# A change to a kernel

A Trainium2 kernel in raw Bass. Each change is traced through the code before it is run; then its result is given, and at the end why.

## The inputs

From the reference program:

~~~python
kernel_name = 'mk_xattn_ffn_d1_seqx_r4_0f6ec2'
~~~

The reference program's inputs, by name, type and shape:

~~~text
x: float32 [16, 256, 256]
ctx_1024: float32 [16, 256, 256]
L0_ffn_w_gate: float32 [704, 256]
L0_ffn_w_up: float32 [704, 256]
L0_ffn_w_down: float32 [256, 704]
~~~

## The kernel

This version passes the check below. Parts that the changes do not touch are left out, as marked.

~~~python
import concourse.bass as bass
from concourse import mybir
from contextlib import ExitStack
fp32 = mybir.dt.float32
bf16 = mybir.dt.bfloat16
fp32r = mybir.dt.float32r
int32 = mybir.dt.int32
ALU = mybir.AluOpType
ACT = mybir.ActivationFunctionType
AX = mybir.AxisListType
B, S, D = 16, 256, 256
H, DK = 16, 16
QT = S // 128
FI = 704
BLK = 16
TILES = B * QT
NT = 6
FH = FI // 2
HG = 4
NG = H // HG
ENDS = ((0, FH), (FH, FI))
EPS = 1e-5
PROD = 6 * DK
# ... lines 24 to 26 left out
WS = WCOLS // B
LOTS = 8 + NT
ROWS = PROD + 2
RING = 4
IDENTS, CONSTS = 4, 9
AHEAD = 22
LEAD = 3
SCALE, GRID = 1, 0
class Step:
    def __init__(self, first, count, period, i=None):
        self.first, self.count, self.period, self.i = first, count, period, i
    def item(self, off):
        t = self.first + off
        return t if self.i is None else self.i * self.period + t
    def times(self, off, per, more=0):
        t = max(per * (self.first + off) + more, 0)
        return t if self.i is None else self.i * (self.period * per) + t
    def turn(self, off, ring, per=1):
        t = per * ((self.first + off) // ring + 1)
        return t if self.i is None else self.i * (self.period // ring * per) + t
    def slot(self, off, ring):
        return (self.first + off) % ring
    def has(self, off):
        return 0 <= self.first + off < self.count
def steps(eng, body, begin, start, turns, period, end, count):
    for t in range(begin, start):
        body(Step(t, count, period))
    with eng.Fori(0, turns) as i:
        for c in range(period):
            body(Step(start + c, count, period, i))
    for t in range(start + turns * period, end):
        body(Step(t, count, period))
def attention_steps(eng, body, start=1):
    steps(eng, body, -LEAD, start, (B - LEAD - 1) // RING, RING, B - 1, B)
def ffn_steps(eng, body):
    steps(eng, body, 0, 5, (TILES - 10) // 2, 2, TILES + 3, TILES)
def program(nc, x, x_p, ctx_in, ctx_t, wg_in, wu_in, wd_in, out):
# ... lines 64 to 69 left out
    with es:
        def sb(name, shape, dt=fp32):
            return es.enter_context(nc.sbuf_tensor(name, shape, dt))
        def pb(name, shape, dt=fp32):
            return es.enter_context(nc.psum_tensor(name, shape, dt))
        def sem(name):
            return es.enter_context(nc.semaphore(name))
        X1 = sb("X1", [128, TILES * D])
        W = sb("W", [128, WCOLS])
        WN = [W[:, m * NT * D:(m + 1) * NT * D].rearrange("p (r c) -> p r c", c=D) for m in range(2)]
        WD = W[:, 2 * NT * D:].rearrange("p (r c) -> p r c", r=2)
        WC = sb("WC", [128, WS])
        wmax, winv = sb("wmax", [128, WS // BLK]), sb("winv", [128, WS // BLK])
# ... lines 83 to 89 stand in the diff
        KR = sb("KR", [128, 512])
        KP = [sb(f"KP{r}", [128, 3, 512], bf16) for r in range(2)]
        QP = [sb(f"QP{r}", [128, 3, 512], bf16) for r in range(2)]
        stage = es.enter_context(ExitStack())
        def sa(name, shape, dt=fp32):
            return stage.enter_context(nc.sbuf_tensor(name, shape, dt))
        KS, QS = [None] * RING, [None] * RING
        for r in range(RING):
            KS[r], QS[r] = (sa(f"{n}S{r}", [128, H, S], bf16) for n in "KQ")
        stage.close()
        WH = [sa(f"WH{m}", [128, 2, FI], fp32r) for m in range(2)]
        WL = [sa(f"WL{m}", [128, 2, FI], fp32r) for m in range(2)]
        WDH, WDL = (sa(f"WD{n}", [128, NT, D], fp32r) for n in "HL")
        XH, XL = ([sa(f"X{n}{r}", [128, 2, 128], fp32r) for r in range(2)] for n in "HL")
        HN = [sa(f"HN{r}", [128, FI]) for r in range(2)]
        HQ = [sa(f"HQ{r}", [128, NT * 128]) for r in range(2)]
        HH, HL = ([sa(f"H{n}{r}", [128, NT, 128], fp32r) for r in range(2)] for n in "HL")
        stage.close()
        shared = sb("shared", [128, RING * H * S])
        VA = [sb(f"VA{r}", [128, QT, H, 32]) for r in range(2)]
        P = [sb(f"P{r}", [128, HG, QT, S]) for r in range(2)]
        OT = [sb(f"OT{r}", [128, NG, S]) for r in range(2)]
        stats = sb("stats", [128, QT, 6])
        mv = sb("mv", [128, QT, 2])
        ve = [sb(f"ve{r}", [128, QT]) for r in range(2)]
        rstd = [sb(f"rstd{r}", [128, QT]) for r in range(2)]
        nmean, qbias = sb("nmean", [128, QT]), [sb(f"qbias{r}", [128, QT]) for r in range(2)]
        MF = [sb(f"MF{r}", [128, QT, H]) for r in range(2)]
        MP = [sb(f"MP{r}", [128, QT, 2, H], bf16) for r in range(2)]
        MT = [sb(f"MT{r}", [2 * H, S], bf16) for r in range(2)]
        rden = sb("rden", [128, H])
        onrm = [sb(f"onrm{q}", [128, H, DK]) for q in range(QT)]
        fstats, fmv0, xmax0 = sb("fstats", [128, 6]), sb("fmv0", [128, 2]), sb("xmax0", [128, D // BLK])
        hmax_end = sb("hmax_end", [128, FI // BLK])
        fve, frstd = ([sb(f"{n}{r}", [128, 2]) for r in range(2)] for n in ("fve", "frstd"))
        fneg, fbias = ([sb(f"{n}{r}", [128, 1]) for r in range(2)] for n in ("fneg", "fbias"))
        xscale, xinv = ([sb(f"{n}{r}", [128, D // BLK]) for r in range(2)] for n in ("xscale", "xinv"))
        hscale, hinv = ([sb(f"{n}{r}", [128, FI // BLK]) for r in range(2)] for n in ("hscale", "hinv"))
        XN, XQ, OB = ([sb(f"{n}{r}", [128, D]) for r in range(2)] for n in ("XN", "XQ", "OB"))
        SG = [sb(f"SG{r}", [128, FH]) for r in range(2)]
        SC = [pb(f"SC{r}", [128, QT, S]) for r in range(3)]
        MXB = pb("MX", [128, 2, QT, S])
        MX = [MXB[:, r, :, :] for r in range(2)]
        PV = pb("PV", [128, 2, S])
# ... lines 134 to 140 left out
        hmax = bank(SC[1])[:, FH:FH + FI // BLK]
# ... lines 142 to 145 left out
        HSQ, XSQ = SQ[:, 0:FI], SQ[:, FI:FI + D]
        HSQ_END = [G.bitcast(int32), SQ[:, 0:FI - FH]]
        DP_END, HP_END = bank(SC[1])[:, 0:D], [XP.rearrange("p (b c) -> p b c", c=128), TA.rearrange("p (b c) -> p b c", c=128)]
        HP = T[:, :, :].rearrange("p a (b c) -> p (a b) c", c=128)[:, 0:NT, :]
        x_loaded, kt_loaded, qn_loaded, c_loaded = ([sem(f"{n}{r}") for r in range(RING)] for n in
                                                    ("x_loaded", "kt_loaded", "qn_loaded", "c_loaded"))
        stacked = [sem(f"stacked{r}") for r in range(RING)]
        m_stacked = [sem(f"m_stacked{r}") for r in range(2)]
        consts = sem("consts")
        ve_ready, rstd_ready, qbias_ready, qn_ready = (sem(n) for n in ("ve_ready", "rstd_ready", "qbias_ready", "qn_ready"))
        stats_seq, var_ready, k_rest, neg_ready = (sem(n) for n in ("stats_seq", "var_ready", "k_rest", "neg_ready"))
        k_low, q_tr, m_tr, o_tr = sem("k_low"), sem("q_tr"), sem("m_tr"), sem("o_tr")
        k_out, q_out = sem("k_out"), sem("q_out")
        v_ready = sem("v_ready")
        mx_ready, mx_done = sem("mx_ready"), sem("mx_done")
        m_hi, m_parts, mt_ready = sem("m_hi"), sem("m_parts"), sem("mt_ready")
# ... lines 162 to 171 stand in the diff
        f_stats, f_aggr, fve_ready, fneg_ready = (sem(n) for n in ("f_stats", "f_aggr", "fve_ready", "fneg_ready"))
        frstd_ready, fbias_ready = sem("frstd_ready"), sem("fbias_ready")
        xn_ready, x_max, x_lim, x_inv, xm_ready = (sem(n) for n in ("xn_ready", "x_max", "x_lim", "x_inv", "xm_ready"))
        xsq_ready, x_up, x_grid, xq_ready = (sem(n) for n in ("xsq_ready", "x_up", "x_grid", "xq_ready"))
        xp_ready, xh_ready, xsub_ready, xt_ready = (sem(n) for n in ("xp_ready", "xh_ready", "xsub_ready", "xt_ready"))
        gu_ready, silu_done, h_done = sem("gu_ready"), sem("silu_done"), sem("h_done")
        h_max, h_lim, h_inv, hm_ready = (sem(n) for n in ("h_max", "h_lim", "h_inv", "hm_ready"))
        hsq_ready, h_up, h_grid, hq_ready = (sem(n) for n in ("hsq_ready", "h_up", "h_grid", "hq_ready"))
        hp_ready, hh_ready, hsub_ready, ht_ready = (sem(n) for n in ("hp_ready", "hh_ready", "hsub_ready", "ht_ready"))
        down_ready, out_ready = sem("down_ready"), sem("out_ready")
        stored = [sem(f"stored{r}") for r in range(2)]
        passed = sem("passed")
        block = es.enter_context(nc.Block())
        def tiles(b):
            return bass.ds(b * (QT * D), QT * D)
        def gate(eng):
            eng.sem_inc(passed, 1)
        def tile(t):
            return X1[:, bass.ds(t * D, D)]
        def half(z, n):
            lo, hi = ENDS[n]
            return z[:, lo:hi]
        def half_scales(z, n):
            lo, hi = ENDS[n]
            return z[:, lo // BLK:hi // BLK]
# ... lines 197 to 201 left out
        for m in range(2):
            for k in range(2):
                for a in range(2):
                    rs = range(3 * a, 3 * a + 3)
                    cols = slice(384 * a, min(FI, 384 * a + 384))
                    lots.append(((WH[m][:, k, cols], WL[m][:, k, cols]),
                                 [WN[m][0:min(128, FI - 128 * r), r, 128 * k:128 * (k + 1)] for r in rs]))
        for c in range(NT):
            lots.append(((WDH[:, c, :], WDL[:, c, :]), [WD[:, r, 128 * c:128 * (c + 1)] for r in range(2)]))
# ... lines 211 to 215 left out
        def _(sp):
            def load_first(b, r):
                sp.dma_start(QN[r][:, :, :, :, :].rearrange("p q e d a -> p q (e d a)"),
                             xp_d[:, bass.ds(b * QT, QT), :]).then_inc(qn_loaded[r], 16)
                sp.dma_start(KT[r][:, :], t_d[:, bass.ds(b, 1), :].rearrange("p a c -> p (a c)")).then_inc(kt_loaded[r], 16)
            def load_context(b, r):
                sp.dma_start(C[r][:, :, :], c_d[:, bass.ds(b * QT, QT), :]).then_inc(c_loaded[r], 16)
            def load_x(b, r):
                sp.dma_start(X1[:, tiles(b)].rearrange("p (q c) -> p q c", q=QT),
                             x_d[:, bass.ds(b * QT, QT), :]).then_inc(x_loaded[r], 16)
            def stack(dst, parts, order, r):
# ... lines 227 to 240 stand in the diff
            def first_keys(b):
                for n, rows in enumerate(((0, 3, 5), (1, 4))):
                    sp.wait_ge(k_out, 2 * b + n + 1)
                    part(KS[b], KP[b], n, rows, b)
                sp.wait_ge(k_low, b + 1)
                part(KS[b], KP[b], 2, (2,), b)
            def first_queries(b):
                for n, rows in enumerate(((0, 1, 2), (3, 4), (5,))):
                    sp.wait_ge(q_out, 3 * b + n + 1)
# ... lines 250 to 263 stand in the diff
                    gate(sp)
                    load_first(st.item(RING), st.slot(RING, RING))
                if st.first >= 0 and st.has(2):
                    load_context(st.item(2), st.slot(2, RING))
                if st.first >= 0 and st.has(1):
                    load_x(st.item(1), st.slot(1, RING))
                if st.has(LEAD):
                    r = st.slot(LEAD, RING)
                    sp.wait_ge(k_low, st.times(LEAD, 1, 1))
                    gate(sp)
                    sp.wait_ge(sc_ready, st.times(0, H, 1))
                    gate(sp)
                    stack(KS[r], KP[st.slot(LEAD, 2)], (0, 1, 2, 0, 1, 0), r)
                if st.has(1):
                    sp.wait_ge(mt_ready, st.times(1, 1, 1))
                    gate(sp)
                    r = st.slot(1, 2)
                    sp.dma_start(QS[st.slot(1, RING)][PROD:ROWS, :, :].rearrange("d h t -> d (h t)"),
                                 MT[r][:, :]).then_inc(m_stacked[r], 16)
                if st.first == -1:
                    load_first(3, 3)
                if st.has(LEAD):
                    sp.wait_ge(q_out, st.times(LEAD, 3, 3))
                    gate(sp)
                    stack(QS[r_q(st)], QP[st.slot(LEAD, 2)], (0, 0, 0, 1, 1, 2), r_q(st))
# ... lines 289 to 296 stand in the diff
                if st.has(-3):
                    r = st.slot(-3, 2)
                    sp.wait_ge(out_ready, st.times(-3, 1, 1))
# ... lines 300 to 306 stand in the diff
            for r in range(2):
                sp.wait_ge(stored[r], 16 * (TILES // 2))
        @block.gpsimd
        def _(pool):
            nc.gpsimd.memset(ident[:, :], 0.0).then_inc(consts, 1)
            nc.gpsimd.memset(identb[:, :], 0.0).then_inc(consts, 1)
            pool.wait_ge(consts, 2)
            for m in (ident, identb):
# ... lines 315 to 318 left out
            nc.gpsimd.memset(mhalf[:, :], -0.5).then_inc(consts, 1)
            for r, first in enumerate((sc_ready, o_tr)):
                nc.gpsimd.memset(VA[r][:, :, :, DK:DK + 1], 1.0).then_inc(first, 1)
            pool.wait_ge(sc_ready, 1)
            pool.wait_ge(o_tr, 1)
            for r in range(2):
                nc.gpsimd.memset(VA[r][:, :, :, DK + 1:32], 0.0).then_inc(consts, 1)
            pool.wait_ge(consts, CONSTS)
            nc.gpsimd.memset(WN[0][64:128, NT - 1, :], 0.0).then_inc(w_zeroed, 1)
            nc.gpsimd.memset(WN[1][64:128, NT - 1, :], 0.0).then_inc(w_zeroed, 1)
            pool.wait_ge(w_zeroed, 2)
# ... lines 330 to 335 stand in the diff
                    for q in range(QT):
                        xt = X1[:, bass.ds(st.item(-2) * (QT * D) + q * D, D)]
                        pool.wait_ge(o_norm, st.times(-2, QT, q + 1))
                        nc.gpsimd.tensor_tensor(xt, xt, onrm[q][:, :, :].rearrange("p h d -> p (h d)"),
                                                ALU.add).then_inc(x1_ready, 1)
                if st.has(LEAD) and st.first > -LEAD:
                    r, rc = st.slot(LEAD, 2), st.slot(LEAD, RING)
                    pool.wait_ge(k_out, st.times(LEAD, 2, 1))
                    pool.wait_ge(k_low, st.times(LEAD, 1))
                    gate(pool)
# ... lines 346 to 355 stand in the diff
                    nc.gpsimd.tensor_tensor(qbias[r][:, :], nmean[:, :], rstd[r][:, :], ALU.mult).then_inc(qbias_ready, 1)
                    pool.wait_ge(k_rest, st.times(LEAD, 1, 1))
                    pool.wait_ge(k_out, st.times(LEAD, 2, 2))
                    gate(pool)
                    nc.gpsimd.tensor_tensor(KP[r][:, 2, :], KR[:, :], KP[r][:, 1, :], ALU.subtract).then_inc(k_low, 1)
                if st.has(1):
                    r, rc = st.slot(1, 2), st.slot(1, RING)
                    pool.wait_ge(c_loaded[rc], st.turn(1, RING, 16))
                    pool.wait_ge(pv_done, st.times(0, NG))
                    gate(pool)
# ... lines 366 to 371 stand in the diff
                    gate(pool)
                    nc.gpsimd.tensor_tensor(ws, ws, WC[:, :], ALU.add).then_inc(w_grid, 1)
                    pool.wait_ge(w_grid, st.times(GRID, 2, 1))
                    gate(pool)
                    nc.gpsimd.tensor_tensor(ws, ws, WC[:, :], ALU.subtract).then_inc(w_grid, 1)
                    pool.wait_ge(w_grid, st.times(GRID, 2, 2))
                    gate(pool)
                    nc.gpsimd.tensor_tensor(blocks(ws), blocks(ws), each(wscale[st.slot(GRID, 2)][:, :]),
                                            ALU.mult).then_inc(w_done, 1)
                if st.has(SCALE):
                    ws = wslice(st, SCALE)
                    pool.wait_ge(w_seq, st.times(SCALE, 4, 4))
                    gate(pool)
                    nc.gpsimd.tensor_tensor(blocks(ws), blocks(ws), each(winv[:, :]), ALU.mult).then_inc(w_scaled, 1)
            LR = (TILES - 1) % 2
            def scale_end(n):
                pool.wait_ge(h_inv, TILES + n)
                z = blocks(half(HN[LR], n))
                nc.gpsimd.tensor_tensor(z, z, each(half_scales(hinv[LR], n)), ALU.mult).then_inc(hm_ready, 1)
            def quantise_end(n):
                pool.wait_ge(h_grid, TILES + n)
                pool.wait_ge(hp_ready, TILES - 2)
                nc.gpsimd.tensor_tensor(blocks(half(HQ[LR], n)), blocks(half(HN[LR], n)), each(half_scales(hscale[LR], n)),
                                        ALU.mult).then_inc(hq_ready, 1)
            def ffn_step(st):
# ... lines 397 to 401 left out
                if st.has(-1):
                    r = st.slot(-1, 2)
                    pool.wait_ge(h_inv, st.times(-1, 1, 1))
                    nc.gpsimd.tensor_tensor(blocks(HN[r][:, :]), blocks(HN[r][:, :]), each(hinv[r][:, :]),
                                            ALU.mult).then_inc(hm_ready, 1)
                if st.first == TILES - 1:
                    scale_end(0)
                if st.has(4):
# ... lines 410 to 412 left out
                    nc.gpsimd.tensor_tensor(frstd[r][:, :], fve[r][:, :], mhalf[:, :], ALU.pow).then_inc(frstd_ready, 1)
                if st.has(-1):
# ... lines 415 to 417 left out
                    nc.gpsimd.tensor_tensor(blocks(HQ[r][:, 0:FI]), blocks(HN[r][:, :]), each(hscale[r][:, :]),
                                            ALU.mult).then_inc(hq_ready, 1)
                if st.has(3):
                    r = st.slot(3, 2)
                    pool.wait_ge(x_inv, st.times(3, 1, 1))
                    nc.gpsimd.tensor_tensor(blocks(XN[r][:, :]), blocks(XN[r][:, :]), each(xinv[r][:, :]),
                                            ALU.mult).then_inc(xm_ready, 1)
                if st.has(2):
# ... lines 426 to 428 left out
                    nc.gpsimd.tensor_tensor(blocks(XQ[r][:, :]), blocks(XN[r][:, :]), each(xscale[r][:, :]),
                                            ALU.mult).then_inc(xq_ready, 1)
                if st.has(4):
# ... lines 432 to 434 left out
                    nc.gpsimd.tensor_tensor(fbias[r][:, :], fneg[r][:, :], frstd[r][:, 0:1],
                                            ALU.mult).then_inc(fbias_ready, 1)
            steps(pool, attention_step, -LEAD, 2, 2, RING, B - 1, B)
            for t in (-4, -3):
                ffn_step(Step(t, TILES, 2))
            attention_step(Step(B - 1, B, RING))
            for t in (-2, -1):
                ffn_step(Step(t, TILES, 2))
            attention_step(Step(B, B, RING))
            attention_step(Step(B + 1, B, RING))
            pool.wait_ge(sc_ready, B * H + 1)
            for r in range(2):
                nc.gpsimd.memset(HQ[r][:, FI:], 0.0).then_inc(zeroed, 1)
            ffn_steps(pool, ffn_step)
        @block.scalar
        def _(act):
# ... lines 451 to 471 left out
            def maxima_out(st):
# ... lines 473 to 476 left out
                nc.scalar.activation(MT[r][:, :], TA16[0:2 * H, 0:S], ACT.Copy).then_inc(mt_ready, 1)
            def exp(st, g, j):
# ... lines 479 to 481 left out
                act.wait_ge(sc_ready, st.times(0, H, h + 2))
# ... lines 483 to 492 left out
            def first_steps(st, nx):
                key_part(st, 0)
                key_part(st, 1)
                for q in range(QT):
                    normalise(st, q)
                key_part(nx, 0)
                part_out(QP[0], TB, 0, q_tr, q_out, st)
                key_part(nx, 1)
                part_out(QP[0], TB, 1, q_tr, q_out, st)
                part_out(QP[0], TB, 2, q_tr, q_out, st)
                for q in range(QT):
# ... lines 504 to 512 stand in the diff
                    return
                if st.first == 1 - LEAD:
                    return
                for g in range(NG):
                    for j in range(HG):
                        exp(st, g, j)
                        if (g, j) == (0, 2) and st.has(LEAD):
                            key_part(st, 0)
                        if (g, j) == (0, 3) and st.has(GRID):
                            act.wait_ge(w_scaled, st.times(GRID, 1, 1))
                            act.wait_ge(w_grid, st.times(GRID, 2))
                            nc.scalar.activation(WC[:, :], wslice(st, GRID), ACT.Abs, scale=MAGIC).then_inc(w_abs, 1)
                        if (g, j) == (0, 3) and st.has(-1):
                            evacuate(st, -1, 1)
                        if (g, j) == (0, 3) and st.has(LEAD):
                            key_part(st, 1)
# ... lines 529 to 535 stand in the diff
                                part_out(QP[st.slot(LEAD, 2)], TB, n, q_tr, q_out, st)
                        if (g, j) == (2, 3) and st.first >= 0 and st.has(1):
                            maxima_out(st)
                        if (g, j) == (3, 1) and st.has(0):
                            evacuate(st, 0, 0)
                        if st.first == B - 1 and HG * g + j < LOTS:
                            weights_out(HG * g + j)
            def weights_out(n):
# ... lines 544 to 564 left out
            def ffn_step(st):
# ... lines 566 to 576 left out
                if st.has(3):
# ... lines 578 to 580 left out
                    gate(act)
# ... lines 582 to 587 left out
                elif st.has(-1):
# ... lines 589 to 618 left out
                    nc.scalar.activation(XSQ, XN[r][:, :], ACT.Square, scale=CURVE).then_inc(xsq_ready, 1)
            attention_steps(act, attention_step)
            for t in (-4, -3):
                ffn_step(Step(t, TILES, 2))
            attention_step(Step(B - 1, B, RING))
            for t in (-2, -1):
                ffn_step(Step(t, TILES, 2))
            attention_step(Step(B, B, RING))
# ... lines 627 to 633 stand in the diff
            def maximum(st, g, j):
                off, h = divmod(HG * g + j + AHEAD, H)
                if not st.has(off):
                    return
                dve.wait_ge(mx_ready, st.times(off, H, h + 1))
                nc.vector.tensor_reduce(MF[st.slot(off, 2)][:, :, h:h + 1], MX[h % 2][:, :, :], AX.X, ALU.max,
                                        negate=True).then_inc(mx_done, 1)
            def statistics(st):
                rc = st.slot(LEAD, RING)
                dve.wait_ge(qn_loaded[rc], st.turn(LEAD, RING, 16))
                dve.wait_ge(ve_ready, st.times(LEAD, 2))
                for q in range(QT):
                    nc.vector.bn_stats(stats[:, q, :], QN[rc][:, q, :, :, :].rearrange("p e d a -> p (e d a)")).then_inc(stats_seq, 1)
            def aggregate(st):
                for q in range(QT):
                    dve.wait_ge(stats_seq, st.times(LEAD, 4, 2))
                    gate(dve)
                    nc.vector.bn_aggr(mv[:, q, :], stats[:, q, :]).then_inc(stats_seq, 1)
            def maxima_high(st):
                r = st.slot(1, 2)
                dve.wait_ge(mx_done, st.times(1, H, H))
# ... lines 655 to 664 left out
            def output(st, q):
                dve.wait_ge(x1_ready, st.times(-2, QT, q + 1))
                dve.wait_ge(o_den, st.times(-1, 2, q + 1))
                nc.vector.tensor_tensor(onrm[q][:, :, :], heads[:, :, 0:DK],
                                        rden[:, :].unsqueeze(2).to_broadcast([128, H, DK]),
                                        ALU.mult).then_inc(o_norm, 1)
            def limits(amax, scale, inv, sem_, per, first, st, off):
                dve.wait_ge(sem_, st.times(off, per, first))
                nc.vector.tensor_scalar(scale, amax, 1 / 6, TINY, ALU.mult, ALU.max).then_inc(sem_, 1)
                nc.vector.tensor_scalar(inv, amax, UP / 6, TINY * UP, ALU.mult, ALU.max).then_inc(sem_, 1)
            def invert(inv, sem_, per, first, st, off):
                dve.wait_ge(sem_, st.times(off, per, first + 2))
# ... lines 677 to 686 stand in the diff
            def weight_limits(st):
                limits(wmax[:, :], wscale[st.slot(SCALE, 2)][:, :], winv[:, :], w_seq, 4, 1, st, SCALE)
            def weight_inverses(st):
                invert(winv[:, :], w_seq, 4, 1, st, SCALE)
            def round_weights(st):
                dve.wait_ge(w_abs, st.times(GRID, 1, 1))
                nc.vector.tensor_scalar(WC[:, :], WC[:, :], MAGIC * ONE, None, ALU.max).then_inc(w_c, 1)
            def weights_out(n):
                dve.wait_ge(wh_out, n + 1)
                high, low = lots[n][0]
                nc.vector.tensor_tensor(low, w_bank(n)[:, 0:low.shape[1]], high.bitcast(fp32),
                                        ALU.subtract).then_inc(w_out, 1)
# ... lines 699 to 708 stand in the diff
                    return
# ... lines 710 to 719 stand in the diff
                            output(st, 0)
                        if (g, j) == (2, 1) and st.has(1):
                            maxima_high(st)
# ... lines 723 to 734 stand in the diff
            def inner(st, a):
                dve.wait_ge(gu_ready, st.times(0, 4, 2 * a + 2))
                dve.wait_ge(silu_done, st.times(0, 2, a + 1))
                if a == 0:
                    dve.wait_ge(hq_ready, st.times(-1, 1))
                nc.vector.tensor_tensor(HN[st.slot(0, 2)][:, a * FH:(a + 1) * FH], U, SG[a][:, :],
                                        ALU.mult).then_inc(h_done, 1)
            def result(st):
# ... lines 743 to 747 left out
                nc.vector.tensor_tensor(OB[r][:, :], dp, tile(st.item(-3)), ALU.add).then_inc(out_ready, 1)
            def block_limits(amax, scale, inv, done):
                nc.vector.tensor_scalar(scale, amax, -SHIFT / 6, -TINY * SHIFT, ALU.mult, ALU.min).then_inc(done, 1)
                nc.vector.tensor_scalar(inv, amax, UP * SHIFT / 6, TINY * UP * SHIFT, ALU.mult, ALU.max).then_inc(done, 1)
            def round_up(z, square, done):
                nc.vector.scalar_tensor_tensor(z, square, BASE, z, ALU.add, ALU.add).then_inc(done, 1)
            def round_back(z, square, done):
                nc.vector.scalar_tensor_tensor(z, square, BASE, z, ALU.add, ALU.subtract).then_inc(done, 1)
# ... lines 756 to 770 left out
            def ffn_step(st):
# ... lines 772 to 777 left out
                if st.first == 0:
                    dve.wait_ge(pv_out, 2 * B)
                if st.has(4):
                    dve.wait_ge(x1_ready, st.times(4, 1, 1))
                    gate(dve)
# ... lines 783 to 789 left out
                if st.has(4):
                    r = st.slot(4, 2)
                    dve.wait_ge(f_stats, st.times(4, 1, 1))
                    gate(dve)
# ... lines 794 to 796 left out
                    nc.vector.tensor_scalar(fve[r][:, 0:1], mean_var[:, 1:2], EPS, None, ALU.add).then_inc(fve_ready, 1)
# ... lines 798 to 802 left out
                if st.has(4):
                    nc.vector.tensor_scalar(fneg[st.slot(4, 2)][:, :], mean_var[:, 0:1], -1.0, None,
                                            ALU.mult).then_inc(fneg_ready, 1)
# ... lines 806 to 822 left out
                elif st.has(0):
# ... lines 824 to 840 left out
            attention_steps(dve, attention_step)
            for t in (-4, -3):
                ffn_step(Step(t, TILES, 2))
            attention_step(Step(B - 1, B, RING))
            for t in (-2, -1):
                ffn_step(Step(t, TILES, 2))
            attention_step(Step(B, B, RING))
            ffn_steps(dve, ffn_step)
        @block.tensor
        def _(pe):
            def flip(bank, src):
                for e in range(2):
                    for q in range(QT):
                        at = e * S + q * 128
                        last = nc.tensor.matmul(bank[:, at:at + 128], src[:, q, e, :, :].rearrange("p d a -> p (d a)"),
                                                ident[:, :], start=(at == 0), stop=False, is_transpose=True,
# ... lines 857 to 860 left out
            def queries(st, n):
                if n == 0:
                    pe.wait_ge(qn_ready, st.times(LEAD, QT, QT))
                    pe.wait_ge(q_out, st.times(LEAD, 3))
                    flip(TB, QN[st.slot(LEAD, RING)]).then_inc(q_tr, 1)
                else:
                    pe.wait_ge(q_out, st.times(LEAD, 3, n))
                    rest(TB, QP[st.slot(LEAD, 2)][:, n - 1, :], n == 2).then_inc(q_tr, 1)
            def maxima(st):
                pe.wait_ge(m_parts, st.times(1, 1, 1))
                pe.wait_ge(o_norm, st.times(-1, 2, 1))
                for q in range(QT):
                    last = nc.tensor.transpose(TA16[0:2 * H, q * 128:(q + 1) * 128],
# ... lines 874 to 880 left out
                for g in range(NG):
                    last = nc.tensor.transpose(TA[:, g * 128:(g + 1) * 128],
                                               OT[st.slot(-1, 2)][:, g, q * 128:(q + 1) * 128], ident[:, :])
                last.then_inc(o_tr, 1)
            def scores(st, g, j):
                if not st.has(0):
                    return
                h, r = HG * g + j, st.slot(0, RING)
# ... lines 889 to 896 stand in the diff
                                            QS[r][0:ROWS, h, :], start=True, stop=True)
                last.then_inc(sc_ready, 1)
            def max_scores(st, g, j):
                off, h = divmod(HG * g + j + AHEAD, H)
                if not st.has(off):
                    return
                r = st.slot(off, RING)
                if h == 0:
                    pe.wait_ge(stacked[r], st.turn(off, RING, 192))
                pe.wait_ge(mx_done, st.times(off, H, h - 1))
                for q in range(QT):
                    last = nc.tensor.matmul(MX[h % 2][:, q, :], QS[r][0:PROD, h, q * 128:(q + 1) * 128],
                                            KS[r][0:PROD, h, :], start=True, stop=True)
                last.then_inc(mx_ready, 1)
            def values(st, g):
# ... lines 912 to 915 left out
                pe.wait_ge(exp_done, st.times(off, H, HG * (g + 1)))
                if g == 0:
                    pe.wait_ge(v_ready, st.times(off, 1, 1))
                if g % 2 == 0:
                    pe.wait_ge(pv_out, st.times(off, 2, g // 2))
                for k in range(QT):
                    for j in range(HG):
                        last = nc.tensor.matmul(PV[32 * j:32 * (j + 1), g % 2, :], VA[r][:, k, HG * g + j, :],
                                                P[g % 2][:, j, k, :], start=(k == 0), stop=(k == QT - 1))
                last.then_inc(pv_done, 1)
            def transpose_weights(n):
                ends = 2 * NT * D if n < 8 else 2 * NT * D + NT * 128 + 128 * (n - 7)
                pe.wait_ge(w_done, -(-ends // WS))
                if n == 0:
                    pe.wait_ge(mx_done, B * H)
                if n >= 2:
                    pe.wait_ge(w_out, n - 1)
                for j, src in enumerate(lots[n][1]):
# ... lines 934 to 936 left out
            def first_steps(st, nx):
                for n in range(3):
                    queries(st, n)
                for n in range(2):
                    queries(nx, n)
            def attention_step(st):
                if st.first == -LEAD:
                    first_steps(st, Step(1 - LEAD, B, RING))
                    return
                for g in range(NG):
# ... lines 947 to 957 stand in the diff
                            outputs(st, 0)
                        if (g, j) == (3, 1) and st.has(-1):
                            outputs(st, 1)
                        if st.first == B - 1 and HG * g + j < LOTS:
                            transpose_weights(HG * g + j)
                        if (g, j) == ((0, 3), (1, 1), (2, 2), (3, 3))[g]:
                            values(st, g)
            def term(dst, x, w, chunks, first=False, last=False):
                for i, c in enumerate(chunks):
# ... lines 967 to 969 left out
            def inner(st, a, m):
# ... lines 971 to 975 left out
                elif a == 0:
# ... lines 977 to 993 left out
            def transpose_end(n):
# ... lines 995 to 999 left out
                for i, c in enumerate(chunks_end[n]):
                    last = turn(HP_END[n][:, i, :], HQ[LR][:, 128 * c:128 * (c + 1)], i == 0)
                last.then_inc(hp_ready, 1)
            def lows_end(n):
                pe.wait_ge(hh_ready, TILES + n)
                lo, hi = chunks_end[n][0], chunks_end[n][-1] + 1
                low_part(HP_END[n].rearrange("p k t -> p (k t)"),
                         HH[LR][:, lo:hi, :].rearrange("p k t -> p (k t)")).then_inc(hsub_ready, 1)
# ... lines 1008 to 1020 left out
            def ffn_step(st):
# ... lines 1022 to 1024 left out
                if st.has(-2):
                    r = st.slot(-2, 2)
                    pe.wait_ge(hq_ready, st.times(-2, 1, 1))
                    if st.first == 2:
                        pe.wait_ge(zeroed, 2)
                        pe.wait_ge(o_norm, QT * B)
# ... lines 1031 to 1036 left out
                if st.has(1):
# ... lines 1038 to 1040 left out
                    if st.first == -1:
                        pe.wait_ge(exp_done, B * H)
# ... lines 1043 to 1058 left out
                if st.has(-2):
# ... lines 1060 to 1063 left out
                    elif st.has(3):
# ... lines 1065 to 1073 left out
            attention_steps(pe, attention_step)
            for t in (-4, -3):
                ffn_step(Step(t, TILES, 2))
            attention_step(Step(B - 1, B, RING))
            pe.wait_ge(w_out, LOTS)
            for t in (-2, -1):
                ffn_step(Step(t, TILES, 2))
            attention_step(Step(B, B, RING))
            ffn_steps(pe, ffn_step)
_INS = ["x", "x_p", "ctx_1024", "ctx_t", "L0_ffn_w_gate", "L0_ffn_w_up", "L0_ffn_w_down"]
def kernel(**inputs):
# ... lines 1085 to 1089 left out
    ctx = inputs["ctx_1024"].reshape(B, S, H // 2, 2, DK)
    by_parity = inputs["x"].reshape(B, S, H // 2, 2, DK).transpose(0, 1, 3, 4, 2).reshape(B, S, D)
    laid_out = dict(inputs, x_p=by_parity, ctx_t=ctx.transpose(0, 4, 2, 3, 1).reshape(B, DK * H // 2, 2 * S))
# ... lines 1093 to 1096 left out
    args.append(nc.dram_tensor("out_0", (B, S, D), fp32, kind="ExternalOutput").ap())
# ... lines 1098 to 1100 left out
~~~

## The check

Each version is built for the chip and then run in the instruction-level simulator with its race detector on. The run must end, and the outputs must be finite and agree with the reference within bounds. A version can fail by a data race, a semaphore race, a deadlock, NaN or inf, wrong values, a read of memory that it has not written, or a refusal by the build. The simulator fills memory that was never written with NaN and refuses most reads of bytes that still belong to an earlier tile.

## Change 1, to the kernel above

~~~diff
--- before.py
+++ after.py
@@ -83,7 +83,7 @@
         wscale = [sb(f"wscale{r}", [128, WS // BLK]) for r in range(2)]
         ident, identb, negidentb = sb("ident", [128, 128]), sb("identb", [128, 128], bf16), sb("negidentb", [128, 128], bf16)
         negident = sb("negident", [128, 128], fp32r)
-        mhalf, ones = sb("mhalf", [128, QT]), sb("ones", [128, (ROWS - PROD) * H * S // 128], bf16)
+        mhalf = sb("mhalf", [128, QT])
         C = [sb(f"C{r}", [128, QT, D]) for r in range(RING)]
         QN = [sb(f"QN{r}", [128, QT, 2, DK, H // 2]) for r in range(RING)]
         KT = [sb(f"KT{r}", [128, 512]) for r in range(RING)]
@@ -162,10 +162,10 @@
         sc_ready, exp_done = sem("sc_ready"), sem("exp_done")
         pv_done, pv_out = sem("pv_done"), sem("pv_out")
         o_den, o_norm, x1_ready = sem("o_den"), sem("o_norm"), sem("x1_ready")
-        w_zeroed, w_loaded = sem("w_zeroed"), [sem(f"w_loaded{m}") for m in range(3)]
+        w_zeroed, w_begun, w_loaded = sem("w_zeroed"), sem("w_begun"), [sem(f"w_loaded{m}") for m in range(3)]
         w_seq, w_scaled, w_abs, w_c, w_grid, w_done = (sem(n) for n in
             ("w_seq", "w_scaled", "w_abs", "w_c", "w_grid", "w_done"))
-        ones_ready, ones_out = sem("ones_ready"), sem("ones_out")
+        ones_ready = sem("ones_ready")
         w_tr, w_out = sem("w_tr"), sem("w_out")
         zeroed = sem("zeroed")
         wh_out = sem("wh_out")
@@ -227,14 +227,25 @@
                 for j, p in enumerate(order):
                     sp.dma_start(dst[j:PROD:6, :, :].rearrange("d h t -> d (h t)"),
                                  parts[:, p, :]).then_inc(stacked[r], 16)
-            def load_square(m, w):
+            def load_blocks(m, w, lo, hi, done):
+                sp.dma_start(WN[m][:, lo:hi, :], w[lo * 128:hi * 128, :].rearrange("(r p) c -> p r c", p=128)
+                             ).then_inc(done, 16)
+            def load_last(m, w):
                 full = FI // 128
-                sp.dma_start(WN[m][:, 0:full, :], w[0:full * 128, :].rearrange("(r p) c -> p r c", p=128)
-                             ).then_inc(w_loaded[m], 16)
                 sp.dma_start(WN[m][0:FI - full * 128, full, :], w[full * 128:FI, :]).then_inc(w_loaded[m], 16)
-            def load_rest():
-                load_square(1, wu_in)
-                sp.dma_start(WD[:, :, 0:FI], wd_in.rearrange("(r p) c -> p r c", p=128)).then_inc(w_loaded[2], 16)
+            def load_down(r):
+                sp.dma_start(WD[:, r, 0:FI], wd_in[128 * r:128 * (r + 1), :]).then_inc(w_loaded[2], 16)
+            def load_weights(t):
+                if t == -1:
+                    load_blocks(0, wg_in, 2, 5, w_loaded[0])
+                    load_last(0, wg_in)
+                if t == 0:
+                    load_blocks(1, wu_in, 0, 3, w_loaded[1])
+                if t == 1:
+                    load_blocks(1, wu_in, 3, 5, w_loaded[1])
+                    load_last(1, wu_in)
+                if t in (2, 3):
+                    load_down(t - 2)
             def part(dst, parts, p, rows, r):
                 for j in rows:
                     sp.dma_start(dst[j:PROD:6, :, :].rearrange("d h t -> d (h t)"), parts[:, p, :]).then_inc(stacked[r], 16)
@@ -250,14 +261,14 @@
                     part(QS[b], QP[b], n, rows, b)
             load_first(0, 0)
             load_first(1, 1)
+            load_first(2, 2)
             first_keys(0)
             first_queries(0)
-            load_first(2, 2)
             first_keys(1)
             first_queries(1)
             load_context(0, 0)
             sp.wait_ge(w_zeroed, 4)
-            load_square(0, wg_in)
+            load_blocks(0, wg_in, 0, 2, w_begun)
             def attention_step(st):
                 if st.first >= 0 and st.has(RING):
                     sp.wait_ge(v_ready, st.times(0, 1, 1))
@@ -289,8 +300,7 @@
                 if st.first == -1:
                     load_context(1, 1)
                     load_x(0, 0)
-                if st.first == 0:
-                    load_rest()
+                load_weights(st.first)
             def r_q(st):
                 return st.slot(LEAD, RING)
             def ffn_step(st):
@@ -300,7 +310,7 @@
                     gate(sp)
                     sp.dma_start(o_d[:, bass.ds(st.item(-3), 1), :].rearrange("p a c -> p (a c)"),
                                  OB[r][:, :]).then_inc(stored[r], 16)
-            steps(sp, attention_step, -1, 1, (B - RING - 1) // RING, RING, B - 1, B)
+            steps(sp, attention_step, -1, RING, (B - RING) // RING - 1, RING, B - 1, B)
             attention_step(Step(B - 1, B, RING))
             attention_step(Step(B, B, RING))
             ffn_steps(sp, ffn_step)
@@ -330,6 +340,12 @@
             for r in range(2):
                 nc.gpsimd.memset(WD[:, r, FI:], 0.0).then_inc(w_zeroed, 1)
             pool.wait_ge(w_zeroed, 4)
+            def row_of_ones(r, st):
+                pool.wait_ge(k_low, st.first + LEAD + 1)
+                if st.has(1):
+                    pool.wait_ge(v_ready, st.first + 2)
+                nc.gpsimd.memset(KS[r][PROD:ROWS, :, :], 1.0).then_inc(ones_ready, 1)
+                pool.wait_ge(ones_ready, r + 1)
             def attention_step(st):
                 if st.has(-2):
                     pool.wait_ge(x_loaded[st.slot(-2, RING)], st.turn(-2, RING, 16))
@@ -346,10 +362,11 @@
                     nc.gpsimd.tensor_tensor(KR[:, :], KT[rc][:, :], KP[r][:, 0, :], ALU.subtract).then_inc(k_rest, 1)
                 if st.has(LEAD):
                     r = st.slot(LEAD, 2)
-                    pool.wait_ge(stats_seq, st.times(LEAD, 4, 4))
-                    gate(pool)
-                    nc.gpsimd.tensor_scalar(ve[r][:, :], mv[:, :, 1], EPS, None, ALU.add).then_inc(ve_ready, 1)
-                    nc.gpsimd.tensor_scalar(nmean[:, :], mv[:, :, 0], -1.0, None, ALU.mult).then_inc(ve_ready, 1)
+                    if st.first > -LEAD:
+                        pool.wait_ge(stats_seq, st.times(LEAD, 4, 4))
+                        gate(pool)
+                        nc.gpsimd.tensor_scalar(ve[r][:, :], mv[:, :, 1], EPS, None, ALU.add).then_inc(ve_ready, 1)
+                        nc.gpsimd.tensor_scalar(nmean[:, :], mv[:, :, 0], -1.0, None, ALU.mult).then_inc(ve_ready, 1)
                     pool.wait_ge(ve_ready, st.times(LEAD, 2, 2))
                     nc.gpsimd.tensor_tensor(rstd[r][:, :], ve[r][:, :], mhalf[:, :], ALU.pow).then_inc(rstd_ready, 1)
                     pool.wait_ge(rstd_ready, st.times(LEAD, 1, 1))
@@ -366,6 +383,8 @@
                     nc.gpsimd.tensor_scalar(VA[r][:, :, :, 0:DK],
                                             C[rc][:, :, :].rearrange("p q (h d) -> p q h d", d=DK),
                                             1.0, 0.0, ALU.mult, ALU.add).then_inc(v_ready, 1)
+                if 1 - LEAD <= st.first < 1 - LEAD + RING:
+                    row_of_ones(st.first + LEAD - 1, st)
                 if st.has(GRID):
                     ws = wslice(st, GRID)
                     pool.wait_ge(w_c, st.times(GRID, 1, 1))
@@ -504,9 +523,6 @@
                     normalise(nx, q)
                 for n in range(3):
                     part_out(QP[1], TB, n, q_tr, q_out, nx)
-                act.wait_ge(ones_ready, 1)
-                for r in range(RING):
-                    nc.scalar.dma_start(KS[r][PROD:ROWS, :, :].rearrange("d h t -> d (h t)"), ones[:, :]).then_inc(ones_out, 16)
             def attention_step(st):
                 if st.first == -LEAD:
                     first_steps(st, Step(1 - LEAD, B, RING))
@@ -529,7 +545,7 @@
                         if (g, j) == (1, 2) and st.has(LEAD):
                             for q in range(QT):
                                 normalise(st, q)
-                        if (g, j) == (2, 3) and st.first < 0:
+                        if (g, j) == (2, 0) and st.first < 0:
                             maxima_out(st)
                         for n, at in enumerate(((2, 0), (2, 3), (3, 3))):
                             if (g, j) == at and st.has(LEAD):
@@ -627,7 +643,6 @@
             ffn_steps(act, ffn_step)
         @block.vector
         def _(dve):
-            nc.vector.memset(ones[:, :], 1.0).then_inc(ones_ready, 1)
             dve.wait_ge(consts, IDENTS)
             nc.vector.tensor_scalar(negidentb[:, :], identb[:, :], -1.0, None, ALU.mult).then_inc(neg_ready, 1)
             nc.vector.tensor_scalar(negident[:, :], ident[:, :], -1.0, None, ALU.mult).then_inc(neg_ready, 1)
@@ -677,10 +692,12 @@
                 nc.vector.reciprocal(inv, inv).then_inc(sem_, 1)
             def weight_maxima(st):
                 if st.first == -SCALE:
+                    dve.wait_ge(w_begun, 16)
+                elif st.first == 0:
                     dve.wait_ge(w_loaded[0], 32)
-                elif st.first == 2:
-                    dve.wait_ge(w_loaded[1], 32)
-                    dve.wait_ge(w_loaded[2], 16)
+                elif st.first == RING:
+                    dve.wait_ge(w_loaded[1], 48)
+                    dve.wait_ge(w_loaded[2], 32)
                 dve.wait_ge(w_scaled, st.times(SCALE, 1))
                 nc.vector.tensor_reduce(wmax[:, :], blocks(wslice(st, SCALE)), AX.X, ALU.max,
                                         apply_absolute_value=True).then_inc(w_seq, 1)
@@ -699,10 +716,14 @@
             def first_steps(st, nx):
                 statistics(st)
                 aggregate(st)
+                dve.wait_ge(stats_seq, 4)
+                nc.vector.tensor_scalar(ve[0][:, :], mv[:, :, 1], EPS, None, ALU.add).then_inc(ve_ready, 1)
+                nc.vector.tensor_scalar(nmean[:, :], mv[:, :, 0], -1.0, None, ALU.mult).then_inc(ve_ready, 1)
                 dve.wait_ge(k_out, 1)
                 nc.vector.tensor_tensor(KR[:, :], KT[0][:, :], KP[0][:, 0, :], ALU.subtract).then_inc(k_rest, 1)
-                statistics(nx)
-                aggregate(nx)
+                for later in (nx, Step(2 - LEAD, B, RING)):
+                    statistics(later)
+                    aggregate(later)
             def attention_step(st):
                 if st.first == -LEAD:
                     first_steps(st, Step(1 - LEAD, B, RING))
@@ -710,10 +731,10 @@
                 for g in range(NG):
                     for j in range(HG):
                         maximum(st, g, j)
-                        if (g, j) == (0, 3) and st.has(LEAD) and st.first > 1 - LEAD:
+                        if (g, j) == (0, 3) and st.has(LEAD) and st.first > 2 - LEAD:
                             statistics(st)
                             aggregate(st)
-                        if (g, j) == ((1, 1) if st.first >= 0 else (3, 3)) and st.has(SCALE):
+                        if (g, j) == ((1, 1) if st.first > 0 else (3, 3)) and st.has(SCALE):
                             weight_maxima(st)
                         if (g, j) == (2, 1) and st.has(-1):
                             denominators(st, 0)
@@ -723,12 +744,12 @@
                             maxima_low(st)
                         if (g, j) == (2, 3) and st.has(GRID):
                             round_weights(st)
-                        if (g, j) == ((3, 0) if st.first >= 0 else (3, 3)) and st.has(SCALE):
+                        if (g, j) == ((3, 0) if st.first > 0 else (3, 3)) and st.has(SCALE):
                             weight_limits(st)
                         if (g, j) == (3, 1) and st.has(-1):
                             denominators(st, 1)
                             output(st, 1)
-                        if (g, j) == ((3, 2) if st.first >= 0 else (3, 3)) and st.has(SCALE):
+                        if (g, j) == ((3, 2) if st.first > 0 else (3, 3)) and st.has(SCALE):
                             weight_inverses(st)
                         if st.first == B - 1 and HG * g + j < LOTS:
                             weights_out(HG * g + j)
@@ -889,8 +910,10 @@
                 if h == 0:
                     pe.wait_ge(m_stacked[st.slot(0, 2)], st.turn(0, 2, 16))
                     if st.first == 0:
-                        pe.wait_ge(ones_out, 16 * RING)
+                        pe.wait_ge(ones_ready, 1)
                         pe.wait_ge(consts, CONSTS)
+                    if st.first in (1, 2, 3):
+                        pe.wait_ge(ones_ready, st.first + 1)
                 pe.wait_ge(exp_done, st.times(0, H, h - 2 if h > 2 else (0, -2, -1)[h]))
                 for k in range(QT):
                     last = nc.tensor.matmul(SC[h % 3][:, k, :], KS[r][0:ROWS, h, k * 128:(k + 1) * 128],
@@ -947,11 +970,13 @@
                     for j in range(HG):
                         scores(st, g, j)
                         max_scores(st, g, j)
-                        if (g, j) == (2, 3) and st.first < 0 and st.has(1):
+                        if (g, j) == (2, 2) and st.first < 0 and st.has(1):
                             maxima(st)
-                        for n, at in enumerate(((2, 1), (2, 3), (3, 1))):
-                            if (g, j) == at and st.has(LEAD) and (n == 2 or st.first > 1 - LEAD):
+                        for n, at in enumerate(((2, 1), (2, 3), (3, 1)) if st.first >= 0 else ((2, 2), (3, 0), (3, 2))):
+                            if (g, j) == at and st.has(LEAD) and st.first > 1 - LEAD:
                                 queries(st, n)
+                        if (g, j) == (2, 3) and st.first == 1 - LEAD:
+                            queries(st, 2)
                         if (g, j) == (2, 3) and st.first >= 0 and st.has(1):
                             maxima(st)
                         if (g, j) == (1, 3) and st.has(-1):
~~~

### Trace

1. Hunks in order.
- `ones` tile dropped; `mhalf` kept.
- `w_begun` added, `ones_out` removed.
- SP weight loaders split by blocks and steps; targets `WN[0]`, `WN[1]`, `WD`; semaphores `w_begun`, `w_loaded[0..2]`.
- `load_first(2, 2)` moved earlier; SP loop start 1 becomes `RING`.
- Pool: `row_of_ones` memsets `KS[r][96:98]`; item 0's `ve`/`nmean` skipped on Pool.
- Act: the ones DMAs removed; early `maxima_out` moves from (2,3) to (2,0).
- DVE: `ones` memset removed; weight waits changed; item 0's `ve[0]`/`nmean` done here; item 2's statistics moved into `first_steps`; step 0's weight work moved to (3,3).
- PE: waits on `ones_ready`; early `maxima` and `queries` moved.

2. Does every read of the ones rows follow a write? Pool runs `steps(pool, attention_step, -LEAD, 2, ...)`, so steps -3..1 are unrolled. `1 - LEAD <= st.first < 1 - LEAD + RING` is -2..1, giving r = 0, 1, 2, 3. The rolled steps have first 2..5 and never match. PE step 0 waits `ones_ready` 1; steps 1, 2, 3 wait 2, 3, 4, with slots 1, 2, 3. On PE's later turns the constants are already met. Each memset is followed by `pool.wait_ge(ones_ready, r + 1)`, so count r+1 means exactly memsets 0..r. The stack DMAs write `dst[j:PROD:6]`, rows below 96, and never erase the ones. `max_scores` reads `0:PROD` only. The memset is SBUF bf16, starting at partition 96, legal for GpSimd.

3. Can `row_of_ones` block? At -2 it waits `k_low` 2, incremented by Pool just before. At -1: `k_low` 3, `v_ready` 1; at 0: 4 and 2; at 1: 5 and 3. Each is a count Pool itself reaches earlier in that same step. Closed.

4. Do the weight counts match the loads? `w_begun` receives one DMA, 16. `w_loaded[0]` receives blocks 2:5 plus the last, 32. `w_loaded[1]` receives 0:3, 3:5 and the last, 48. `w_loaded[2]` receives two, 32. DVE waits 16, 32, 48, 32: full totals, so partial engine increments cannot satisfy them early. This follows the Trainium skill's DMA page, which says only the full increment means all data landed.

5. Do slices stay inside what was waited for? `WCOLS` is left out. The layout implies 2·6·256 + 2·768 = 4608 (the end formula is `2 * NT * D + NT * 128 + 128 * (n - 7)`, with n = 13 giving 4608), so `WS` = 288.
Item 0 is columns 0..287, within blocks 0 and 1 (0..511). Item 1 is 288..575, touching block 2, at step 0 behind `w_loaded[0]` 32. Item 4 ends at 1440, below 1536. Item 5 is 1440..1727 and first touches `WN[1]`; its step is 4 = `RING`, where the new wait stands. DVE's loop starts at 1 with period 4, so first = 4 is reached at c = 3 of turn 0. On later turns the wait is already satisfied. Zeroed padding is disjoint from the loads, and SP waits `w_zeroed` 4 first.

6. Does SP reach those loads in time and keep valid loop predicates? `steps(sp, ..., -1, 4, 2, 4, 15, 16)` unrolls -1..3, rolls 4..11, unrolls 12..14, then 15 and 16. In the loop `has(RING)` covers items 8..15, all valid; step 12 has none. `load_weights` matches only -1..3, all unrolled, so each load occurs once. `load_down(1)` is at the end of step 3, after `q_out` 21, which Act produces in its step 3. DVE needs it at step 4 (1,1). Nothing in SP step 3 depends on DVE step 4.

7. Who writes `ve[0]` and `nmean` before Pool's first `pow`? DVE waits `stats_seq` 4, which both bn_stats and both bn_aggr of item 0 give, then issues two `tensor_scalar`, raising `ve_ready` to 2. Pool skips its pair at -3 and waits `ve_ready` 2. Pool's own increments for item 1 come only after `stats_seq` 8. DVE reaches that only after `statistics(nx)` has passed `ve_ready` 2. No two producers can meet one wait.

8. Can item 2's statistics, now in `first_steps`, deadlock? They wait `ve_ready` 4. Pool gives it at step -2 after `k_out` 3, `k_low` 1 and `stats_seq` 8. `k_out` 3 is Act's `key_part(nx, 0)`, after `normalise` of item 0, which needs `qbias_ready` from Pool step -3. That step needs DVE's `k_rest` 1, already issued. `qn_loaded[2]` comes from a load now issued before any SP wait in that prologue. `ve_ready` 4 also orders the reuse of `stats` and `mv` behind their readers. DVE step -1 is skipped by `st.first > 2 - LEAD`, so item 2 is not repeated, and step 0 takes item 3.

9. Does moving step 0's weights to (3,3) invert a wait? DVE's (2,3) `round_weights` needs Act's `w_abs` 1, behind `w_scaled` 1 from Pool step -1. DVE then does maxima, limits and inverses, `w_seq` 5..8. Pool step 0 needs `w_c` 1, then `w_seq` 8, and gives `w_scaled` 2. Act's next wait on that is step 1 (0,3); DVE's is step 1 (1,1). DVE step 1's earlier `statistics` needs `ve_ready` 8, raised earlier in Pool step 0. `wmax` and `winv` reuse is held by `w_scaled` 1.

10. Early PE/Act order at step -1. Act: `key_part` twice, `normalise` at (1,2), `maxima_out` at (2,0), then parts at (2,0), (2,3), (3,3). PE: `maxima` then `queries` 0 at (2,2), 1 at (3,0), 2 at (3,2).
Act's block on the maxima needs DVE's parts after index 9+22 = 31, head 15 of item 0, issued by PE at (2,1). `maxima_high` and, from the line numbers, `maxima_low` stand at that position. Before `maxima`, PE (2,2) also runs `max_scores` for item 1 head 0, needing `stacked[1]` 192. Those DMAs need `q_out` 6 and `k_low` 2, both produced from Act's `first_steps`. Hidden `maxima_out` waits cannot be inspected; PE and Act nevertheless agree on the order.

11. `queries(st, 2)` at step -2 (2,3): it waits `q_out` 5. `first_steps` issued parts 0 and 1, and Act evacuates part 1 before part 2 of item 1, so 5 arrives. Act's `q_tr` 6 then comes from this call. The general loop excludes step -2 through `st.first > 1 - LEAD`, so it is issued once.

12. Removed waits: `ones_out` had one printed waiter, replaced in the same hunk. `CONSTS` did not count the ones memset, so 9 still stands. SBUF use shrinks; the semaphore count is unchanged.

13. No fault is found. The riskiest new access is PE's read of `KS[r][0:ROWS]`, closed by `pe.wait_ge(ones_ready, st.first + 1)`; next is item 5's slice, closed by the `RING` wait. Residual doubt rests on left-out waits in the moved Act helper. The forecast is a pass.

Verdict before the run: it passes the check (chance of passing: 88 in 100).

### Result

The version passed the check. It also gave the right result on a Trainium2 chip.

## Why change 1 passed

A near version failed with a semaphore race:

~~~text
SemaphoreRace: SP (I-122) increments semaphore 151:w_loaded0 from 16 to 32 and is not ordered after DVE (I-2702)'s wait for it >= 16, which can be met by SP (I-96) (incremented it to 16) and also by this update: on hardware the wait may pass after either.
~~~

From that version to this one:

~~~diff
--- before.py
+++ after.py
@@ -163,5 +163,5 @@
         pv_done, pv_out = sem("pv_done"), sem("pv_out")
         o_den, o_norm, x1_ready = sem("o_den"), sem("o_norm"), sem("x1_ready")
-        w_zeroed, w_loaded = sem("w_zeroed"), [sem(f"w_loaded{m}") for m in range(3)]
+        w_zeroed, w_begun, w_loaded = sem("w_zeroed"), sem("w_begun"), [sem(f"w_loaded{m}") for m in range(3)]
         w_seq, w_scaled, w_abs, w_c, w_grid, w_done = (sem(n) for n in
             ("w_seq", "w_scaled", "w_abs", "w_c", "w_grid", "w_done"))
@@ -228,7 +228,7 @@
                     sp.dma_start(dst[j:PROD:6, :, :].rearrange("d h t -> d (h t)"),
                                  parts[:, p, :]).then_inc(stacked[r], 16)
-            def load_blocks(m, w, lo, hi):
+            def load_blocks(m, w, lo, hi, done):
                 sp.dma_start(WN[m][:, lo:hi, :], w[lo * 128:hi * 128, :].rearrange("(r p) c -> p r c", p=128)
-                             ).then_inc(w_loaded[m], 16)
+                             ).then_inc(done, 16)
             def load_last(m, w):
                 full = FI // 128
@@ -238,10 +238,10 @@
             def load_weights(t):
                 if t == -1:
-                    load_blocks(0, wg_in, 2, 5)
+                    load_blocks(0, wg_in, 2, 5, w_loaded[0])
                     load_last(0, wg_in)
                 if t == 0:
-                    load_blocks(1, wu_in, 0, 3)
+                    load_blocks(1, wu_in, 0, 3, w_loaded[1])
                 if t == 1:
-                    load_blocks(1, wu_in, 3, 5)
+                    load_blocks(1, wu_in, 3, 5, w_loaded[1])
                     load_last(1, wu_in)
                 if t in (2, 3):
@@ -269,5 +269,5 @@
             load_context(0, 0)
             sp.wait_ge(w_zeroed, 4)
-            load_blocks(0, wg_in, 0, 2)
+            load_blocks(0, wg_in, 0, 2, w_begun)
             def attention_step(st):
                 if st.first >= 0 and st.has(RING):
@@ -693,7 +693,7 @@
             def weight_maxima(st):
                 if st.first == -SCALE:
-                    dve.wait_ge(w_loaded[0], 16)
+                    dve.wait_ge(w_begun, 16)
                 elif st.first == 0:
-                    dve.wait_ge(w_loaded[0], 48)
+                    dve.wait_ge(w_loaded[0], 32)
                 elif st.first == RING:
                     dve.wait_ge(w_loaded[1], 48)
~~~

The likeliest place to break is the first weight slice. DVE's step -1 calls `weight_maxima`, which needs only blocks 0 and 1 of `WN[0]`, while SP's `load_weights(-1)` issues the other loads of that matrix with nothing ordering them after that wait.

The passing version gives the early load its own semaphore: `load_blocks(0, wg_in, 0, 2, w_begun)` is the only increment of `w_begun`, and DVE waits `w_begun` 16. `w_loaded[0]` then receives exactly two DMAs and is waited at 32, its total. The waits on `w_loaded[1]` at 48 and `w_loaded[2]` at 32 are also totals, so no later increment can meet any of them.

In the near version all three loads of `WN[0]` incremented `w_loaded[0]`, and DVE waited 16, then 48. The message names I-96, which raised it to 16, and SP's I-122, which raises it from 16 to 32, not ordered after DVE's I-2702. I-122 is likely the block 2 to 5 load.

The message states the deciding rule: a wait must not be meetable by another, unordered increment. The Trainium skill's DMA page gives a chip reason: two DMAs in flight on one semaphore can fill the count before the first has fully landed. The near version on a chip is not run.

The trace in hindsight. The forecast was right. Step 4 decided it: counting 16, 32, 48 and 32 as full totals is what excludes the near version's race, though the step never asked why `w_begun` had to be separate.

A slip. Step 10 says of `q_out` 6 and `k_low` 2 "both produced from Act's first_steps"; `k_low` is incremented by Pool's subtraction into `KP[r][:, 2, :]`, its second by Pool's step -2. The order conclusion survives.

Step 5 rests on `WCOLS`, left out, inferred as 4608 and so `WS` 288. Step 10 rests on unseen waits in `maxima_out`. The pass settles, for the simulator, that these orders do not deadlock; the right chip result agrees.

To carry over. When one load is split so that a consumer can start on its first part, check that every increment which a wait on a DMA semaphore does not count is ordered after that wait or after the increments it counts; an early partial count without that order needs its own semaphore.
